# A change to a kernel

A Trainium2 kernel in Tile for eight cores. Each change is traced through the code before it is run; then its result is given, and at the end why.

## The inputs

From the reference program:

~~~python
kernel_name = 'mk_adj_ffn_d1_adj_r2_ac410e'
~~~

The reference program's inputs, by name, type and shape, before any split over the cores:

~~~text
x: bfloat16 [1354, 512]
adj: bfloat16 [1354, 1354]
L0_gnn_weight: bfloat16 [512, 512]
L0_gnn_bias: bfloat16 [512]
L0_ffn_norm_w: bfloat16 [512]
L0_ffn_w_macro: bfloat16 [4, 512]
L0_ffn_w_micro: bfloat16 [4, 2, 512]
L0_ffn_w1: bfloat16 [8, 1024, 512]
L0_ffn_w2: bfloat16 [8, 512, 1024]
~~~

## The kernel

This version passes the check below.

~~~python
import concourse.bass as bass
from concourse import mybir
BF = mybir.dt.bfloat16
F32 = mybir.dt.float32
I32 = mybir.dt.int32
ACT = mybir.ActivationFunctionType
OP = mybir.AluOpType
AX = mybir.AxisListType
ET = mybir.EngineType
G8 = [list(range(8))]
N, D, E, F = 1354, 512, 8, 1024
T, C = 85, 64
TP = 86
JT = [128] * 10 + [74]
EULER = 2.718281828459045
DAS = (384, 256)
LATE = (3, 1)
PCS = ((0,), (1,), (2, 3))
NC = 33
OFF = 172
def first_row(nc, eng, pid):
    row = eng.snap(pid * 170 - ((pid + 1) // 8) * 6)
    return nc.s_assert_within(row, 0, 1184, skip_runtime_bounds_check_because="the core index is 0 to 7")
def input_shard_spec():
    return {}
def kernel(tc, ins, outs):
    nc = tc.nc
    PSUM = bass.MemoryType.PSUM
    with (
        tc.tile_pool(name="sb", bufs=1) as sb,
        tc.tile_pool(name="mm", bufs=4, space=PSUM) as pmm,
        tc.tile_pool(name="mp", bufs=2, space=PSUM) as pmp,
        tc.tile_pool(name="zt", bufs=2, space=PSUM) as pzt,
        tc.manual_schedule(engines={ET.PE, ET.DVE, ET.Activation, ET.Pool, ET.SP}),
    ):
        body(nc, tc, ins, outs, sb, pmm, pmp, pzt)
def body(nc, tc, ins, outs, sb, pmm, pmp, pzt):
    x, adj = ins["x"], ins["adj"]
    wg, bg = ins["L0_gnn_weight"], ins["L0_gnn_bias"]
    nw, wma, wmi = ins["L0_ffn_norm_w"], ins["L0_ffn_w_macro"], ins["L0_ffn_w_micro"]
    w1, w2 = ins["L0_ffn_w1"], ins["L0_ffn_w2"]
    out = outs[0]
    pe, dve, act, pool = nc.tensor, nc.vector, nc.scalar, nc.gpsimd
    def mm():
        return pmm.tile([128, 512], F32, name="mm", tag="mm")
    def tpt():
        return pmm.tile([128, 1024], BF, name="tpt", tag="mm")
    def mpt():
        return pmp.tile([128, 512], F32, name="mp", tag="mp")
    def ztt():
        return pzt.tile([128, 512], F32, name="zt", tag="zt")
    def mat(o, lhsT, rhs, start, stop):
        pe.matmul(o, lhsT=lhsT, rhs=rhs, start=start, stop=stop, skip_group_check=True)
    pact = act.partition_id()
    xa = sb.tile([128, 11, D], BF, name="xa")
    adjr = sb.tile([T, 2, N], BF, name="adjr")
    xo = sb.tile([T, 2, D], BF, name="xo")
    wgs = sb.tile([128, 4, D], BF, name="wgs")
    r13 = sb.tile([13, D], BF, name="r13")
    wb = sb.tile([2, D], BF, name="wb")
    cs = sb.tile([2, 2 * T], BF, name="cs")
    w1n = sb.tile([128, 8, D], BF, name="w1n")
    w2n = sb.tile([128, 4, F], BF, name="w2n")
    def load_x(eng, a, b):
        eng.dma_start(out=xa[:, a:b, :], in_=x[a * 128 : b * 128, :].rearrange("(t p) d -> p t d", p=128))
    load_x(nc.sync, 0, 2)
    load_x(nc.sync, 2, 4)
    pw = nc.sync.snap(nc.sync.partition_id())
    load_x(nc.sync, 8, 10)
    load_x(nc.sync, 6, 8)
    nc.sync.dma_start(out=xa[:74, 10, :], in_=x[1280:1354, :])
    rs_s = first_row(nc, nc.sync, pw)
    nc.sync.dma_start(out=xo[:], in_=x[bass.ds(rs_s, 170), :].rearrange("(p h) d -> p h d", h=2))
    nc.sync.dma_start(out=wgs[:], in_=wg[:, :].rearrange("(k p) d -> p k d", p=128))
    nc.sync.dma_start(out=w1n[:], in_=w1[bass.ds(pw, 1), :, :].rearrange("o (t p) d -> p (o t) d", p=128))
    nc.sync.dma_start(out=w2n[:], in_=w2[bass.ds(pw, 1), :, :].rearrange("o (t p) f -> p (o t) f", p=128))
    rs_a = first_row(nc, act, pact)
    act.dma_start(out=adjr[:], in_=adj[bass.ds(rs_a, 170), :].rearrange("(p h) j -> p h j", h=2))
    load_x(act, 4, 6)
    zero = sb.tile([128, D], BF, name="zero")
    dve.memset(zero[:], 0.0)
    ident = sb.tile([128, 128], BF, name="ident")
    pool.memset(ident[:], 0.0)
    pool.affine_select(out=ident[:], in_=ident[:], compare_op=OP.not_equal, fill=1.0, base=0,
                       pattern=[[-1, 128]], channel_multiplier=1)
    eps5 = sb.tile([128, 1], F32, name="eps5")
    pool.memset(eps5[:], 1e-5)
    pool.dma_start(out=r13[0:4, :], in_=wma[:, :])
    pool.dma_start(out=r13[4:12, :], in_=wmi[:, :, :].rearrange("g e d -> (g e) d"))
    pool.dma_start(out=r13[12:13, :], in_=nw[:].unsqueeze(0))
    pool.dma_start(out=wb[1:2, :], in_=bg[:].unsqueeze(0))
    eps6 = sb.tile([128, 1], F32, name="eps6")
    pool.memset(eps6[:], 1e-6)
    pool.memset(cs[:], 1.0)
    ones = sb.tile([128, 170], BF, name="ones")
    pool.memset(ones[:], 1.0)
    omean = sb.tile([128, 128], BF, name="omean")
    pool.memset(omean[:], -1.0 / D)
    tri = sb.tile([T, T], BF, name="tri")
    pool.affine_select(out=tri[:], in_=ones[:T, :T], compare_op=OP.is_ge, fill=0.0, base=0,
                       pattern=[[1, T]], channel_multiplier=-1)
    pool.affine_select(out=tri[:], in_=tri[:], compare_op=OP.not_equal, fill=OFF + 1.0, base=0,
                       pattern=[[1, T]], channel_multiplier=-1)
    iot = sb.tile([T, C], BF, name="iot")
    pool.iota(iot[:], pattern=[[1, C]], base=OFF + 1, channel_multiplier=0, allow_small_or_imprecise_dtypes=True)
    tie = sb.tile([T, 4, 4], F32, name="tie")
    pool.memset(tie[:], 0.0)
    pool.affine_select(out=tie[:], in_=tie[:], compare_op=OP.is_gt, fill=1e-37, base=0,
                       pattern=[[1, 4], [-1, 4]], channel_multiplier=0)
    eul = sb.tile([T, 2, 8], F32, name="eul")
    pool.memset(eul[:], EULER)
    wf = [sb.tile([128, 4, NC], F32, name=f"wf{L}") for L in range(2)]
    wxh = [sb.tile([128, 4, NC], BF, name=f"wxh{L}") for L in range(2)]
    wxl = [sb.tile([128, 4, NC], BF, name=f"wxl{L}") for L in range(2)]
    pool.memset(wf[0][:, :, 32:33], -1.0 / D)
    pool.memset(wf[1][:, :, 32:33], 0.0)
    def router_w(L, base):
        g4 = base[:, :, 0:4]
        e2 = base[:, :, 4:12].rearrange("p k (g e) -> p k g e", e=2)
        pool.tensor_tensor(wf[L][:, :, 0:16].rearrange("p k (g h) -> p k g h", g=4), g4.unsqueeze(2).to_broadcast([128, 4, 4, 4]),
                           g4.unsqueeze(3).to_broadcast([128, 4, 4, 4]), OP.subtract)
        pool.tensor_tensor(wf[L][:, :, 16:20], e2[:, :, :, 0], e2[:, :, :, 1], OP.subtract)
        pool.tensor_copy(wf[L][:, :, 20:32], base)
        pool.tensor_copy(wxh[L][:], wf[L][:])
        pool.tensor_tensor(wxl[L][:], wf[L][:], wxh[L][:], OP.subtract)
    warm = sb.tile([128, 1], F32, name="warm")
    act.activation(warm[:], eps5[:], ACT.Sqrt)
    def pe_warm_on(w, n):
        for i in range(n):
            mat(w[:, 64:512], zero[:, 0:128], zero[:, 64:512], False, True)
    def pe_warm(n):
        w = ztt()
        for i in range(n):
            mat(w[:], zero[:, 0:128], zero[:], True, True)
    st = sb.tile([128, 11, 6], F32, name="st")
    mv = sb.tile([128, 11, 2], F32, name="mv")
    acc = sb.tile([128, 11, 2], F32, name="acc")
    junk = sb.tile([128, D], BF, name="junk")
    rst = sb.tile([128, 11], F32, name="rst")
    adjS = sb.tile([128, 11, 2 * T], BF, name="adjS")
    def stats(j):
        P = JT[j]
        dve.bn_stats(st[:P, j, :], xa[:P, j, :])
        dve.bn_aggr(mv[:P, j, :], st[:P, j, :])
    def stats_act(j):
        P = JT[j]
        act.activation(junk[:P, :], xa[:P, j, :], ACT.Identity, scale=1.0 / D, accum_out=acc[:P, j, 0:1])
        act.activation(junk[:P, :], xa[:P, j, :], ACT.Square, scale=D ** -0.5, accum_out=acc[:P, j, 1:2])
    def var_dve(j):
        P = JT[j]
        dve.tensor_tensor(acc[:P, j, 0:1], acc[:P, j, 0:1], acc[:P, j, 0:1], OP.mult)
        dve.tensor_tensor(mv[:P, j, 1:2], acc[:P, j, 1:2], acc[:P, j, 0:1], OP.subtract)
    def sqrt(j0, j1):
        P = JT[j0]
        act.activation(rst[:P, j0:j1], mv[:P, j0:j1, 1], ACT.Sqrt, bias=eps5[:P, :])
    def recip(j0, j1):
        P = JT[j0]
        dve.reciprocal(rst[:P, j0:j1], rst[:P, j0:j1])
    adj_bank = {}
    def adj_tr(t, a, b):
        for j in range(a, b):
            P = JT[j]
            for h in range(2):
                o = ((j - a) * 2 + h) * TP
                adj_bank[j] = t, o - h * TP
                pe.transpose(t[:P, o : o + T], adjr[:, h, j * 128 : j * 128 + P], ident[:T, :T])
    def evac(eng, *js):
        for j in js:
            P = JT[j]
            t, o = adj_bank[j]
            src = t[:P, o : o + 2 * TP].rearrange("p (h t) -> p h t", t=TP)[:, :, 0:T]
            dst = adjS[:P, j, :].rearrange("p (h t) -> p h t", h=2)
            if eng is act:
                act.activation(dst, src, ACT.Identity, scale=rst[:P, j : j + 1])
            else:
                dve.tensor_scalar(dst, src, rst[:P, j : j + 1], None, OP.mult)
    ax = [mm(), mm()]
    def ax_mm(*js):
        for j in js:
            P = JT[j]
            for k in range(4):
                mat(ax[k // 2][:, (k % 2) * 170 : (k % 2) * 170 + 170], xa[:P, j, k * 128 : (k + 1) * 128],
                    adjS[:P, j], j == 0 and k % 2 == 0, j == 7)
    pe_warm(10)
    stats(0)
    stats(1)
    stats(2)
    stats_act(3)
    sqrt(0, 3)
    var_dve(3)
    recip(0, 3)
    adj_tr(pmp.tile([128, 1024], BF, name="at0", tag="mp"), 0, 5)
    adj_tr(pmp.tile([128, 1024], BF, name="at1", tag="mp"), 5, 10)
    adj_tr(tpt(), 10, 11)
    evac(act, 0, 1, 2)
    stats(4)
    stats(5)
    stats_act(9)
    sqrt(3, 6)
    ax_mm(0, 1, 2)
    pe_warm(2)
    xtp = [ztt(), ztt()]
    for db in range(4):
        o = (db % 2) * 170
        for h in range(2):
            mat(xtp[db // 2][:, o + h * T : o + h * T + T], xo[:, h, db * 128 : (db + 1) * 128], ident[:T, :T], db % 2 == 0 and h == 0, False)
    wrT = sb.tile([128, 4, 13], F32, name="wrT")
    wrf = sb.tile([128, 4, 12], F32, name="wrf")
    t = tpt()
    for k in range(4):
        pe.transpose(t[:, k * 14 : k * 14 + 13], r13[:, k * 128 : (k + 1) * 128], ident[:13, :13])
    stats(8)
    recip(3, 6)
    evac(act, 3, 4, 5)
    stats(6)
    var_dve(9)
    dve.tensor_copy(wrT[:], t[:, 0:56].rearrange("p (k c) -> p k c", c=14)[:, :, 0:13])
    pool.tensor_tensor(wrf[:], wrT[:, :, 0:12], wrT[:, :, 12:13].to_broadcast([128, 4, 12]), OP.mult)
    wnh = sb.tile([128, 4, 24], BF, name="wnh")
    pool.tensor_copy(wnh[:, :, 0:12], wrf[:])
    pool.tensor_tensor(wnh[:, :, 12:24], wrf[:], wnh[:, :, 0:12], OP.subtract)
    sqrt(8, 10)
    sqrt(6, 7)
    ax_mm(3, 4, 5)
    stats(10)
    recip(8, 10)
    recip(6, 7)
    evac(act, 8)
    sqrt(10, 11)
    evac(act, 9, 6)
    stats(7)
    sqrt(7, 8)
    wcm = pmp.tile([128, 512], F32, name="wcm", tag="mp")
    for k in range(4):
        mat(wcm[0:1, :], omean[:, 0:1], wgs[:, k, :], k == 0, k == 3)
    wm = pmm.tile([128, 512], F32, name="wm", tag="mm")
    for k in range(4):
        mat(wm[:, 0:24], omean[:], wnh[:, k, :], k == 0, k == 3)
    ax_mm(8, 9, 6)
    recip(10, 11)
    evac(dve, 10)
    recip(7, 8)
    evac(dve, 7)
    ax_mm(10, 7)
    wms = sb.tile([128, 24], F32, name="wms")
    wc = sb.tile([128, 4, 12], F32, name="wc")
    dve.tensor_copy(wms[:], wm[:, 0:24])
    pool.tensor_tensor(wms[:, 0:12], wms[:, 0:12], wms[:, 12:24], OP.add)
    pool.tensor_tensor(wc[:], wrf[:], wms[:, 0:12].unsqueeze(1).to_broadcast([128, 4, 12]), OP.add)
    router_w(0, wc[:])
    router_w(1, wrf[:])
    w1T = sb.tile([128, 4, F], BF, name="w1T")
    w2T = sb.tile([128, 8, D], BF, name="w2T")
    def w_tr(i, t):
        if i < 4:
            for f in range(8):
                pe.transpose(t[:, f * 128 : (f + 1) * 128], w1n[:, f, i * 128 : (i + 1) * 128], ident[:])
        else:
            f0 = 2 * (i - 4)
            for f in range(2):
                for k in range(4):
                    pe.transpose(t[:, f * 512 + k * 128 : f * 512 + (k + 1) * 128],
                                 w2n[:, k, (f0 + f) * 128 : (f0 + f + 1) * 128], ident[:])
    def w_out(i, t, eng):
        f0 = 2 * (i - 4)
        dst = w1T[:, i, :] if i < 4 else w2T[:, f0 : f0 + 2, :].rearrange("p f d -> p (f d)")
        if eng is act:
            act.copy(dst, t[:])
        else:
            eng.tensor_copy(dst, t[:])
    axT = sb.tile([128, 4, 2 * T], BF, name="axT")
    act.copy(axT[:, 0:2, :].rearrange("p k t -> p (k t)"), ax[0][:, 0:340])
    dve.tensor_copy(axT[:, 2:4, :].rearrange("p k t -> p (k t)"), ax[1][:, 0:340])
    act.copy(wb[0:1, :], wcm[0:1, :])
    wt0 = tpt()
    w_tr(0, wt0)
    w_out(0, wt0, act)
    cm = mm()
    for db in range(4):
        o = (db % 2) * 170
        for k in range(4):
            mat(xtp[db // 2][:, o : o + 170], wgs[:, k, db * 128 : (db + 1) * 128], axT[:, k, :], False, False)
        if db == 0:
            for k in range(4):
                mat(cm[0:1, 0:170], ones[:, 0:1], axT[:, k, :], k == 0, k == 3)
            dve.tensor_copy(cs[0:1, :], cm[0:1, 0:170])
        if db % 2:
            for d2 in (db - 1, db):
                o = (d2 % 2) * 170
                mat(xtp[db // 2][:, o : o + 170], wb[:, d2 * 128 : (d2 + 1) * 128], cs[:], False, True)
    sel_st = [dict(), dict()]
    def evac_zT(L, zt):
        s = sel_st[L]
        s["zT"] = sb.tile([128, 4, 2 * T], BF, name=f"zT{L}")
        return s["zT"]
    def logits(L, lg, ks, first, last):
        zT = sel_st[L]["zT"]
        for k in ks:
            for h in range(2):
                for w in (wxh, wxl):
                    mat(lg[:T, h * 64 : h * 64 + NC], zT[:, k, h * T : (h + 1) * T], w[L][:, k, :],
                        first and k == ks[0] and h == 0 and w is wxh, last and k == ks[-1] and w is wxl)
    def select(L, lg, early, after):
        s = sel_st[L]
        lm = s["lm"] = sb.tile([T, 2, 13], F32, name=f"lm{L}")
        df = sb.tile([T, 2, 4, 4], F32, name=f"df{L}")
        rank = sb.tile([T, 2, 4], F32, name=f"rank{L}")
        sel = sb.tile([T, 2, 4, 2], F32, name=f"sel{L}")
        mask = sb.tile([T, 2, 4, 2], BF, name=f"mask{L}")
        lgv = lg[:T, 0:128].rearrange("p (h c) -> p h c", h=2)
        dve.tensor_tensor(df[:], lgv[:, :, 0:16].rearrange("p h (g e) -> p h g e", g=4),
                          tie[:].unsqueeze(1).to_broadcast([T, 2, 4, 4]), OP.is_ge)
        dve.tensor_scalar(sel[:, :, :, 0], lgv[:, :, 16:20], 0.0, None, OP.is_ge)
        dve.tensor_reduce(rank[:], df[:], AX.X, OP.add)
        dve.tensor_scalar(sel[:, :, :, 1], lgv[:, :, 16:20], 0.0, None, OP.is_lt)
        early()
        dve.scalar_tensor_tensor(mask[:], rank[:].unsqueeze(3).to_broadcast([T, 2, 4, 2]), 2.0, sel[:], OP.is_lt, OP.mult)
        dve.tensor_copy(lm[:], lgv[:, :, 20:33])
        mk = mask[:].rearrange("p h g e -> p h (g e)")
        cum = mm()
        mat(cum[:T, 0:8], tri[:], mk[:, 0, :], True, True)
        mat(cum[:T, 8:16], tri[:], mk[:, 1, :], True, False)
        mat(cum[:T, 8:16], ones[:T, :T], mk[:, 0, :], False, True)
        S = sb.tile([T, 2, 4, 8, 16], BF, name=f"S{L}")
        for h in range(2):
            mat(cum[:T, 16:24], ones[:T, :T], mk[:, h, :], h == 0, h == 1)
        s["cnt"] = sb.tile([1, 1], I32, name=f"cnt{L}")
        s["cnts"] = sb.tile([1, 8], I32, name=f"cnts{L}")
        after()
        l = lm[:, :, 0:4]
        m = lm[:, :, 4:12].rearrange("p h (g e) -> p h g e", e=2)
        s.update(l=l, m=m, rank=rank, sel=sel, S=S, cum=cum, mk=mk, pos=cum[:T, 0:16].rearrange("p (h e) -> p h e", h=2))
    def onehot(L, h, eng=dve, s0=0, s1=4):
        s = sel_st[L]
        sh = [T, s1 - s0, 8, 16]
        eng.tensor_tensor(s["S"][:, h, s0:s1], s["pos"][:, h, :].unsqueeze(1).unsqueeze(3).to_broadcast(sh),
                          iot[:].rearrange("p (s c) -> p s c", c=16)[:, s0:s1].unsqueeze(2).to_broadcast(sh), OP.is_equal)
    def dispatch(L, zn, during):
        s = sel_st[L]
        s["zn"] = zn
        s["cums"] = sb.tile([T, 24], F32, name=f"cums{L}")
        dve.tensor_copy(s["cums"][:], s["cum"][:T, 0:24])
        s["over"] = sb.tile([T, 2, 8], F32, name=f"over{L}")
        dve.tensor_reduce(s["cnt"][:], s["cums"][0:1, 16:24], AX.X, OP.max)
        dve.tensor_copy(s["cnts"][:], s["cums"][0:1, 16:24])
        S = s["S"]
        cp = [mm() for k in range(4)]
        comp = [sb.tile([128, 8, len(ks), 4, 16], BF, name=f"comp{L}{i}") for i, ks in enumerate(PCS)]
        recv = [sb.tile([128, 8, len(ks), C], BF, name=f"recv{L}{i}") for i, ks in enumerate(PCS)]
        with tc.collective(replica_groups=G8, shared_outs=[r[:] for r in recv], sems=len(PCS)) as cc:
            for k in range(4):
                mat(cp[k][:], zn[0][:, k * 128 : (k + 1) * 128], S[:, 0].rearrange("p s e c -> p (s e c)"), True, False)
            for k in range(4):
                mat(cp[k][:], zn[1][:, k * 128 : (k + 1) * 128], S[:, 1].rearrange("p s e c -> p (s e c)"), False, True)
            n = []
            for i, ks in enumerate(PCS):
                for kk, k in enumerate(ks):
                    src = cp[k][:].rearrange("p (s e c) -> p e s c", s=4, e=8)
                    nws = wrT[:, k, 12:13]
                    if k % 2:
                        dve.tensor_scalar(comp[i][:, :, kk], src, nws, None, OP.mult)
                    else:
                        act.activation(comp[i][:, :, kk], src, ACT.Identity, scale=nws)
                n.append(cc.remote_dma_broadcast_einops(recv[i][:].rearrange("p r k c -> p r (k c)"),
                                                      comp[i][:].rearrange("p e k s c -> p e (k s c)"),
                                                      remote_sem=cc.sems[i], rearrange="R p S f -> S p R f"))
            for i in range(len(PCS)):
                cc.wait_inc(cc.sems[i], n[i], acquire=[recv[i][:]])
            during()
        return recv
    def weights(L, r):
        s = sel_st[L]
        l, m, rank, sel, S = s["l"], s["m"], s["rank"], s["sel"], s["S"]
        dve.tensor_scalar(s["over"][:].rearrange("p h e -> p (h e)"), s["cums"][:, 0:16], float(OFF + C), None, OP.is_gt)
        mx = sb.tile([T, 2], F32, name=f"mx{L}")
        ex = sb.tile([T, 2, 4], F32, name=f"ex{L}")
        sm = sb.tile([T, 2], F32, name=f"sm{L}")
        um = sb.tile([T, 2, 4], F32, name=f"um{L}")
        ue = sb.tile([T, 2, 4, 2], F32, name=f"ue{L}")
        cw = sb.tile([T, 2, 8], F32, name=f"cw{L}")
        ud = sb.tile([T, 2, 4], F32, name=f"ud{L}")
        rb = lambda n: r.unsqueeze(2).to_broadcast([T, 2, n])
        dve.tensor_reduce(mx[:], l, AX.X, OP.max)
        dve.tensor_reduce(um[:], m, AX.X, OP.max)
        dve.tensor_tensor(ex[:], l, mx[:].unsqueeze(2).to_broadcast([T, 2, 4]), OP.subtract)
        dve.tensor_tensor(ue[:], m, um[:].unsqueeze(3).to_broadcast([T, 2, 4, 2]), OP.subtract)
        dve.tensor_tensor(ex[:], ex[:], rb(4), OP.mult)
        dve.tensor_tensor(ue[:], ue[:], r.unsqueeze(2).unsqueeze(3).to_broadcast([T, 2, 4, 2]), OP.mult)
        pool.tensor_tensor(ex[:], eul[:, :, 0:4], ex[:], OP.pow)
        pool.tensor_tensor(ue[:].rearrange("p h g e -> p h (g e)"), eul[:], ue[:].rearrange("p h g e -> p h (g e)"), OP.pow)
        dve.tensor_reduce(sm[:], ex[:], AX.X, OP.add)
        dve.reciprocal(sm[:], sm[:])
        dve.tensor_tensor(ex[:], ex[:], sm[:].unsqueeze(2).to_broadcast([T, 2, 4]), OP.mult)
        dve.scalar_tensor_tensor(ex[:], rank[:], 2.0, ex[:], OP.is_lt, OP.mult)
        dve.tensor_reduce(sm[:], ex[:], AX.X, OP.add)
        dve.tensor_scalar(sm[:], sm[:], 1e-9, None, OP.add)
        dve.reciprocal(sm[:], sm[:])
        dve.tensor_tensor(ex[:], ex[:], sm[:].unsqueeze(2).to_broadcast([T, 2, 4]), OP.mult)
        dve.tensor_reduce(um[:], ue[:], AX.X, OP.add)
        dve.reciprocal(um[:], um[:])
        dve.tensor_scalar(ud[:], um[:], 1e-9, None, OP.add)
        dve.reciprocal(ud[:], ud[:])
        dve.tensor_tensor(um[:], um[:], ud[:], OP.mult)
        dve.tensor_tensor(ex[:], ex[:], um[:], OP.mult)
        dve.tensor_tensor(cw[:].rearrange("p h (g e) -> p h g e", e=2), ex[:].unsqueeze(3).to_broadcast([T, 2, 4, 2]), sel[:], OP.mult)
        Sw = sb.tile([T, 2, 4, 8, 16], BF, name=f"Sw{L}")
        for h in range(2):
            dve.tensor_tensor(Sw[:, h], S[:, h], cw[:, h, :].unsqueeze(1).unsqueeze(3).to_broadcast([T, 4, 8, 16]), OP.mult)
        s["Sw"], s["cw"] = Sw, cw
    a1T = sb.tile([128, 4, F], BF, name="oa1T")
    a2T = sb.tile([128, 8, D], BF, name="oa2T")
    def overflow(L, acc):
        s = sel_st[L]
        EALL = [ET.PE, ET.DVE, ET.Activation, ET.SP, ET.Pool]
        n = nc.values_load(s["cnt"][0:1, 0:1], engines=[ET.PE, ET.DVE, ET.Activation, ET.SP, ET.Pool],
                           skip_runtime_bounds_check_because="only compared")
        with tc.If(n > C, preferred_fallthrough_block=False):
            cwo = sb.tile([T, 8, 2], F32, name=f"cwo{L}")
            zT = sb.tile([128, 4, 2, T], BF, name=f"ozT{L}")
            a1, a2 = w1n, w2n
            oh = sb.tile([128, 8, 2 * T], BF, name=f"oh{L}")
            oy = sb.tile([T, D], F32, name=f"oy{L}")
            dve.tensor_tensor(cwo[:].rearrange("p e h -> p h e"), s["cw"][:], s["over"][:], OP.mult)
            t = pzt.tile([128, 1024], BF, name="ot", tag="zt")
            for k in range(4):
                for h in range(2):
                    pe.transpose(t[:, (k * 2 + h) * TP : (k * 2 + h) * TP + T], s["zn"][h][:, k * 128 : (k + 1) * 128], ident[:T, :T])
            for k in range(4):
                dve.tensor_scalar(zT[:, k], t[:, k * 2 * TP : (k * 2 + 2) * TP].rearrange("p (h t) -> p h t", t=TP)[:, :, 0:T],
                                  wrT[:, k, 12:13], None, OP.mult)
            with tc.For_i(0, 8) as e:
                ne = nc.values_load(s["cnts"][0:1, bass.ds(e, 1)], engines=EALL, skip_runtime_bounds_check_because="only compared")
                with tc.If(ne > C, preferred_fallthrough_block=False):
                    nc.sync.dma_start(out=a1[:], in_=w1[bass.ds(e, 1), :, :].rearrange("o (t p) d -> p (o t) d", p=128))
                    nc.sync.dma_start(out=a2[:], in_=w2[bass.ds(e, 1), :, :].rearrange("o (t p) f -> p (o t) f", p=128))
                    for k in range(4):
                        t = pzt.tile([128, 1024], BF, name="ot", tag="zt")
                        for f in range(8):
                            pe.transpose(t[:, f * 128 : (f + 1) * 128], a1[:, f, k * 128 : (k + 1) * 128], ident[:])
                        act.copy(a1T[:, k, :], t[:])
                    for f in range(0, 8, 2):
                        t = pzt.tile([128, 1024], BF, name="ot", tag="zt")
                        for i in range(2):
                            for k in range(4):
                                pe.transpose(t[:, i * 512 + k * 128 : i * 512 + (k + 1) * 128], a2[:, k, (f + i) * 128 : (f + i + 1) * 128], ident[:])
                        act.copy(a2T[:, f : f + 2, :].rearrange("p f d -> p (f d)"), t[:])
                    for f in range(8):
                        hp = ztt()
                        for k in range(4):
                            mat(hp[:, 0:170], a1T[:, k, f * 128 : (f + 1) * 128], zT[:, k].rearrange("p h t -> p (h t)"), k == 0, k == 3)
                        act.activation(oh[:, f, :], hp[:, 0:170], ACT.Silu)
                    for h in range(2):
                        yp = mpt()
                        for f in range(8):
                            mat(yp[:T, :], oh[:, f, h * T : (h + 1) * T], a2T[:, f, :], f == 0, f == 7)
                        dve.tensor_scalar(oy[:], yp[:T, :], cwo[:, bass.ds(e, 1), h], None, OP.mult)
                        dve.tensor_tensor(acc[:, h, :], acc[:, h, :], oy[:], OP.add)
    def make_P(L):
        s = sel_st[L]
        Pm = sb.tile([128, 4, 2, T], BF, name=f"Pm{L}")
        t = tpt()
        for ss in range(4):
            for h in range(2):
                o = (ss * 2 + h) * TP
                pe.transpose(t[:, o : o + T], s["Sw"][:, h, ss].rearrange("p e c -> p (e c)"), ident[:T, :T])
        dve.tensor_copy(Pm[:].rearrange("p s h t -> p (s h) t"), t[:, 0 : 8 * TP].rearrange("p (j t) -> p j t", t=TP)[:, :, 0:T])
        s["Pm"] = Pm
    def mlp_h(L, recv, mid):
        hT = sb.tile([128, 8, 4, 8, 16], BF, name=f"hT{L}")
        NB = 4
        def part(f, i, hp):
            for kk, k in enumerate(PCS[i]):
                mat(hp[:], w1T[:, k, f * 128 : (f + 1) * 128], recv[i][:, :, kk, :], k == 0, k == 3)
        def evac(f, hp):
            act.activation(hT[:, f].rearrange("p s r c -> p r s c"), hp[:].rearrange("p (r s c) -> p r s c", r=8, s=4), ACT.Silu)
        hps = [mm() for f in range(NB)]
        for i in range(len(PCS)):
            for f in range(NB):
                part(f, i, hps[f])
                if i == len(PCS) - 1:
                    evac(f, hps[f])
        for f in range(NB, 8):
            hp = mm()
            for i in range(len(PCS)):
                part(f, i, hp)
            evac(f, hp)
            if f == 5:
                mid()
        return hT
    def mlp_y(L, hT, mid, late, more=()):
        DA = DAS[L]
        yr = [sb.tile([128, 4, w], BF, name=f"yr{L}{i}") for i, w in enumerate((DA, D - DA))]
        ys = [sb.tile([128, 4, w], BF, name=f"ys{L}{i}") for i, w in enumerate((DA, D - DA))]
        def pieces(cc):
            n = [0, 0]
            for i, (c0, c1) in enumerate(((0, DA), (DA, D))):
                for s in range(4):
                    yp = mm()
                    for f in range(8):
                        mat(yp[:, 0 : c1 - c0], hT[:, f, s].rearrange("p r c -> p (r c)"), w2T[:, f, c0:c1], f == 0, f == 7)
                    if s % 2:
                        dve.tensor_copy(ys[i][:, s, :], yp[:, 0 : c1 - c0])
                    else:
                        act.copy(ys[i][:, s, :], yp[:, 0 : c1 - c0])
                    if i == 0 and s == 1:
                        mid()
                    if i == 1 and s == LATE[L]:
                        cc.wait_inc(cc.sems[0], n[0], acquire=[yr[0][:]])
                        late(cc, yr, 0)
                n[i] = cc.remote_dma_broadcast_einops(yr[i][:], ys[i][:], remote_sem=cc.sems[i], rearrange="R (S c) s d -> S (R c) s d")
            cc.wait_inc(cc.sems[1], n[1], acquire=[yr[1][:]])
            late(cc, yr, 1)
        with tc.collective(replica_groups=G8, shared_outs=[yr[0][:], yr[1][:], *more], sems=2 + len(more)) as cc:
            pieces(cc)
        return yr
    zT = evac_zT(0, xtp)
    dve.tensor_copy(zT[:, 0:2, :].rearrange("p k t -> p (k t)"), xtp[0][:, 0:340])
    zq = sb.tile([128, 4, 2 * T], BF, name="zq")
    def squares(k0, k1):
        act.activation(zq[:, k0:k1, :], zT[:, k0:k1, :], ACT.Square)
    squares(0, 2)
    act.copy(zT[:, 2:4, :].rearrange("p k t -> p (k t)"), xtp[1][:, 0:340])
    squares(2, 4)
    x1p = pmp.tile([128, 1024], BF, name="x1p", tag="mp")
    lg = mm()
    def x1_tr(ks):
        for k in ks:
            for h in range(2):
                pe.transpose(x1p[:T, h * D + k * 128 : h * D + (k + 1) * 128], zT[:, k, h * T : (h + 1) * T], ident[:])
    def sum_squares():
        sq = mm()
        for h in range(2):
            for k in range(4):
                mat(sq[:T, h : h + 1], zq[:, k, h * T : (h + 1) * T], ones[:, 0:1], k == 0 and h == 0, k == 3)
        return sq
    x1_tr((0, 1))
    logits(0, lg, (0, 1), True, False)
    logits(0, lg, (2, 3), False, True)
    sq = sum_squares()
    x1_tr((2, 3))
    wt = [None, pzt.tile([128, 1024], BF, name="wt1", tag="zt"), pzt.tile([128, 1024], BF, name="wt2", tag="zt"),
          pmp.tile([128, 1024], BF, name="wt3", tag="mp")]
    x1s = sb.tile([T, 2, D], BF, name="x1s")
    m2 = sb.tile([T, 2], F32, name="m20")
    rq = sb.tile([T, 2, 2], F32, name="rq")
    eps11 = sb.tile([T, 1], F32, name="eps11")
    pool.memset(eps11[:], 1e-11)
    nmr = sb.tile([T, 2, 2], F32, name="nmr")
    def early0():
        nm = lg[:T, 0:128].rearrange("p (h c) -> p h c", h=2)[:, :, 32]
        dve.tensor_copy(nmean[:], nm)
        dve.tensor_tensor(m2[:], nmean[:], nmean[:], OP.mult)
        dve.scalar_tensor_tensor(m2[:], sq[:T, 0:2], 1.0 / D, m2[:], OP.mult, OP.subtract)
        act.activation(rq[:, 1, :], m2[:], ACT.Sqrt, scale=1.0 + 1e-6, bias=eps11[:])
    def after0():
        dve.reciprocal(rq[:, 1, :], rq[:, 1, :])
        dve.tensor_tensor(nmr[:, 1, :], rq[:, 1, :], nmean[:], OP.mult)
        for i in range(1, 3):
            w_tr(i, wt[i])
    nmean = sb.tile([T, 2], F32, name="nmean")
    select(0, lg, early0, after0)
    onehot(0, 0)
    rs1, rr = rq[:, 0, :], rq[:, 1, :]
    zn = [sb.tile([T, D], BF, name=f"zn0{h}") for h in range(2)]
    for h in range(2):
        act.activation(zn[h][:], x1p[:T, h * D : (h + 1) * D], ACT.Identity, bias=nmr[:, 1, h : h + 1], scale=rr[:, h : h + 1])
    onehot(0, 1)
    act.activation(rq[:, 0, :], m2[:], ACT.Sqrt, bias=eps5[:T, :])
    w_out(1, wt[1], dve)
    w_out(2, wt[2], act)
    zh = sb.tile([T, 2, D], BF, name="zh")
    mp, ztp = [], []
    def during0():
        act.activation(warm[:], eps5[:], ACT.Silu)
        w_tr(3, wt[3])
        w_out(3, wt[3], dve)
        for i, pl, tg in ((4, pzt, "zt"), (5, pmm, "mm"), (6, pmm, "mm"), (7, pmm, "mm")):
            t = pl.tile([128, 1024], BF, name=f"wt{i}", tag=tg)
            w_tr(i, t)
            w_out(i, t, act if i in (7,) else dve)
        act.copy(x1s[:].rearrange("p h d -> p (h d)"), x1p[:T, :])
        dve.reciprocal(rq[:, 0, :], rq[:, 0, :])
        dve.tensor_tensor(nmr[:, 0, :], rq[:, 0, :], nmean[:], OP.mult)
        dve.tensor_scalar(zh[:, 0, :], x1s[:, 0, :], rs1[:, 0:1], nmr[:, 0, 0:1], OP.mult, OP.add)
        dve.tensor_scalar(zh[:, 1, :], x1s[:, 1, :], rs1[:, 1:2], nmr[:, 0, 1:2], OP.mult, OP.add)
    def mid0():
        mp.extend([mpt(), mpt()])
        ztp.extend([ztt(), ztt()])
        for h in range(2):
            mat(mp[h][:T, :], ident[:T, :T], zh[:, h, :], True, False)
        for db in range(4):
            for h in range(2):
                o = (db % 2) * 170 + h * T
                mat(ztp[db // 2][:, o : o + T], zh[:, h, db * 128 : (db + 1) * 128], ident[:T, :T], db % 2 == 0 and h == 0, False)
    recv = dispatch(0, zn, during0)
    weights(0, rr)
    hT = mlp_h(0, recv, lambda: overflow(0, zh))
    act.activation(warm[:], eps5[:], ACT.Sqrt)
    yr = mlp_y(0, hT, lambda: (mid0(), make_P(0)), lambda cc, yr, i: None)
    Pm = sel_st[0]["Pm"]
    zT = evac_zT(1, ztp)
    lg = mm()
    r1 = sb.tile([T, 2], F32, name="r1")
    nA = DAS[0] // 128
    def mixT(i):
        for db in range(4):
            if (db >= nA) != i:
                continue
            o = (db % 2) * 170
            dl = db - nA if i else db
            for s in range(4):
                mat(ztp[db // 2][:, o : o + 170], yr[i][:, s, dl * 128 : (dl + 1) * 128],
                    Pm[:, s].rearrange("p h t -> p (h t)"), False, s == 3)
        for d2 in range(2):
            ks = [db for db in (2 * d2, 2 * d2 + 1) if (db >= nA) == i]
            if ks:
                o = (ks[0] % 2) * 170
                act.copy(zT[:, ks[0] : ks[-1] + 1, :].rearrange("p k t -> p (k t)"), ztp[d2][:, o : o + 170 * len(ks)])
    def mix(i, h):
        c0, c1 = ((0, DAS[0]), (DAS[0], D))[i]
        for s in range(4):
            mat(mp[h][:T, c0:c1], Pm[:, s, h, :], yr[i][:, s, :], False, s == 3)
    mixT(0)
    squares(0, nA)
    mixT(1)
    squares(nA, 4)
    logits(1, lg, range(0, 4), True, True)
    mix(0, 0)
    sq = ztt()
    for h in range(2):
        for k in range(4):
            mat(sq[:T, h : h + 1], zq[:, k, h * T : (h + 1) * T], ones[:, 0:1], k == 0 and h == 0, k == 3)
    act.activation(r1[:], sq[:T, 0:2], ACT.Sqrt, scale=1.0 / D, bias=eps6[:T, :])
    mix(1, 0)
    zn = [sb.tile([T, D], BF, name=f"zn1{h}") for h in range(2)]
    def znorm(h):
        act.activation(zn[h][:], mp[h][:T, :], ACT.Identity, scale=r1[:, h : h + 1])
    def after1():
        mix(0, 1)
        mix(1, 1)
        dve.reciprocal(r1[:], r1[:])
    select(1, lg, lambda: None, after1)
    znorm(0)
    onehot(1, 0)
    znorm(1)
    onehot(1, 1)
    xz = sb.tile([T, 2, D], F32, name="xz")
    def during1():
        act.activation(warm[:], eps5[:], ACT.Silu)
        pe_warm(3)
        for h in range(2):
            dve.tensor_tensor(xz[:, h, :], mp[h][:T, :], x1s[:, h, :], OP.add)
    recv = dispatch(1, zn, during1)
    weights(1, r1[:])
    overflow(1, xz)
    hT = mlp_h(1, recv, lambda: None)
    cols = ((0, DAS[1]), (DAS[1], D))
    ob = [sb.tile([T, 2, c1 - c0], BF, name=f"ob{c0}") for c0, c1 in cols]
    og = [sb.tile([T, 8, 2, cols[0][1]], BF, name="og0")] + [sb.tile([T, 8, D - DAS[1]], BF, name=f"og1{h}") for h in range(2)]
    def tail(cc, yr, i):
        c0, c1 = cols[i]
        Pm = sel_st[1]["Pm"]
        for h in range(2):
            mo = mpt()
            for s in range(4):
                mat(mo[:T, 0 : c1 - c0], Pm[:, s, h, :], yr[i][:, s, :], s == 0, s == 3)
            dve.tensor_tensor(ob[i][:, h, :], mo[:T, 0 : c1 - c0], xz[:, h, c0:c1], OP.add)
            if i == 1:
                n = cc.remote_dma_broadcast_einops(og[1 + h][:], ob[i][:, h, :], remote_sem=cc.sems[3 + h], repeat="R p d -> S p R d")
                cc.wait_inc(cc.sems[3 + h], n, acquire=[og[1 + h][:]])
        if i == 0:
            n = cc.remote_dma_broadcast_einops(og[0][:], ob[0][:], remote_sem=cc.sems[2], repeat="R p h d -> S p R h d")
            cc.wait_inc(cc.sems[2], n, acquire=[og[0][:]])
    mlp_y(1, hT, lambda: make_P(1), tail, [g[:] for g in og])
    many = out[0:1190, :].rearrange("(b p h) d -> h p b d", b=7, h=2)
    rest = out[1190:1354, :].rearrange("(p h) d -> p h d", h=2)
    c0, c1 = cols[0]
    nc.sync.dma_start(out=many[0, :, :, c0:c1], in_=og[0][:, 0:7, 0, :])
    act.dma_start(out=many[1, :, :, c0:c1], in_=og[0][:, 0:7, 1, :])
    nc.sync.dma_start(out=rest[:, :, c0:c1], in_=og[0][3:T, 7])
    c0, c1 = cols[1]
    for h in range(2):
        e = (act, nc.sync)[h]
        e.dma_start(out=many[h, :, :, c0:c1], in_=og[1 + h][:, 0:7, :])
        e.dma_start(out=rest[:, h, c0:c1], in_=og[1 + h][3:T, 7, :])
~~~

## The check

Each version is built for the chip and then run in the instruction-level simulator with its race detector on. The run must end, and the outputs must be finite and agree with the reference within bounds. A version can fail by a data race, a semaphore race, a deadlock, NaN or inf, wrong values, a read of memory that it has not written, or a refusal by the build. The simulator fills memory that was never written with NaN and refuses most reads of bytes that still belong to an earlier tile. Tile gives a tile its slot at its first write; tiles of one tag take their slots in the order in which the code first writes them, while other ready work may be reordered; a deadlock over slots is found when the kernel is built.

## Change 1, to the kernel above

~~~diff
--- before.py
+++ after.py
@@ -128,6 +128,9 @@
     def pe_warm_on(w, n):
         for i in range(n):
             mat(w[:, 64:512], zero[:, 0:128], zero[:, 64:512], False, True)
+    def pe_warm_to(w, n):
+        for i in range(n):
+            mat(w[:], zero[:, 0:128], zero[:], True, True)
     def pe_warm(n):
         w = ztt()
         for i in range(n):
@@ -335,14 +338,16 @@
         sh = [T, s1 - s0, 8, 16]
         eng.tensor_tensor(s["S"][:, h, s0:s1], s["pos"][:, h, :].unsqueeze(1).unsqueeze(3).to_broadcast(sh),
                           iot[:].rearrange("p (s c) -> p s c", c=16)[:, s0:s1].unsqueeze(2).to_broadcast(sh), OP.is_equal)
-    def dispatch(L, zn, during):
-        s = sel_st[L]
-        s["zn"] = zn
+    def counts(L):
+        s = sel_st[L]
         s["cums"] = sb.tile([T, 24], F32, name=f"cums{L}")
         dve.tensor_copy(s["cums"][:], s["cum"][:T, 0:24])
         s["over"] = sb.tile([T, 2, 8], F32, name=f"over{L}")
         dve.tensor_reduce(s["cnt"][:], s["cums"][0:1, 16:24], AX.X, OP.max)
         dve.tensor_copy(s["cnts"][:], s["cums"][0:1, 16:24])
+    def dispatch(L, zn, during):
+        s = sel_st[L]
+        s["zn"] = zn
         S = s["S"]
         cp = [mm() for k in range(4)]
         comp = [sb.tile([128, 8, len(ks), 4, 16], BF, name=f"comp{L}{i}") for i, ks in enumerate(PCS)]
@@ -533,11 +538,15 @@
             for k in range(4):
                 mat(sq[:T, h : h + 1], zq[:, k, h * T : (h + 1) * T], ones[:, 0:1], k == 0 and h == 0, k == 3)
         return sq
+    wrm = mm()
     x1_tr((0, 1))
     logits(0, lg, (0, 1), True, False)
+    pe_warm_to(wrm, 1)
     logits(0, lg, (2, 3), False, True)
+    pe_warm_to(wrm, 1)
     sq = sum_squares()
     x1_tr((2, 3))
+    pe_warm_to(wrm, 2)
     wt = [None, pzt.tile([128, 1024], BF, name="wt1", tag="zt"), pzt.tile([128, 1024], BF, name="wt2", tag="zt"),
           pmp.tile([128, 1024], BF, name="wt3", tag="mp")]
     x1s = sb.tile([T, 2, D], BF, name="x1s")
@@ -565,6 +574,7 @@
     for h in range(2):
         act.activation(zn[h][:], x1p[:T, h * D : (h + 1) * D], ACT.Identity, bias=nmr[:, 1, h : h + 1], scale=rr[:, h : h + 1])
     onehot(0, 1)
+    counts(0)
     act.activation(rq[:, 0, :], m2[:], ACT.Sqrt, bias=eps5[:T, :])
     w_out(1, wt[1], dve)
     w_out(2, wt[2], act)
@@ -644,6 +654,7 @@
     onehot(1, 0)
     znorm(1)
     onehot(1, 1)
+    counts(1)
     xz = sb.tile([T, 2, D], F32, name="xz")
     def during1():
         act.activation(warm[:], eps5[:], ACT.Silu)
~~~

### Trace

1. The hunks in diff order:
 - `pe_warm_to(w, n)` is added: n matmuls of `zero` into all of a given tile, start and stop both True.
 - `dispatch` is split. The copy of `cum` to `cums`, the `over` tile, and the writes of `cnt` and `cnts` move to `counts(L)`.
 - `wrm = mm()` is one more tile of PSUM tag "mm" (four slots). It is written once after each half of `logits(0, ...)` and twice after `x1_tr((2, 3))`.
 - `counts(0)` follows `onehot(0, 1)`, ahead of the Sqrt and the two `w_out` calls.
 - `counts(1)` follows `onehot(1, 1)`.

2. Operands of the added matmul. `zero` is [128, 512] BF16, filled by `dve.memset(zero[:], 0.0)` near the top. The stationary operand is `zero[:, 0:128]`, the moving one has 512 columns, and the output is [128, 512] F32, which is 2048 bytes. The Trainium skill's PSUM page limits a matmul output to one 2 KiB bank, and 512 fp32 fills exactly one. The output is finite zero, and nothing reads it.

3. Does start=True damage the open accumulation in `lg`? The first `pe_warm_to(wrm, 1)` falls between k = 1 and k = 2 of the logits, while `lg` holds partial sums. The same page says that `first_mm` clears written-bits only over the bank it writes and its quadrants. `wrm` is a separate live tile from `lg`, and each is a full bank, so the bits of `lg` survive and `logits(0, lg, (2, 3), False, True)` adds as before. `sq` and `x1p` also have their own banks.

4. Slots of tag "mm", by first write. The `adj_tr` 10 tile, `ax[0]`, `ax[1]` and the `r13` transpose tile fill the four. `wm` is written before `evac(dve, 10)`, but the `r13` tile is already released by the `wrT` copy, so a slot exists. `wt0` takes the slot freed by `evac(dve, 10)`. `cm` and `lg` take slots freed by the `wms` copy or by the two `axT` copies.

5. Can `wrm` as tile 9 block? Ahead of its first write stand `lg`, in use, and `wt0`, `cm`, `ax[0]` and `ax[1]`, whose last readers are `w_out(0, wt0, act)`, the `cs` copy and the `axT` copies. All of these come earlier in the code and need nothing later on PE. `sq` is tile 10 and `cum` tile 11. With `lg`, `wrm`, `sq` and `cum` live there are four tiles for four slots, so none waits on a later instruction.

6. Then `cp[0]` to `cp[3]` need all four slots. `wrm` ends with its second pair of PE writes, before `select`. `lg` ends at the `lm` copy in `select`. `sq` ends at the `m2` step in `early0`. `cum` ends at its last DVE reader, now `counts(0)`. Each precedes the `cp` matmuls in code and waits on no `cp` result. The later `wt5` to `wt7`, `x1p` and the zt tiles follow as before, so no cycle forms.

7. Does `counts(0)` read all it needs? `cum[:T, 0:24]` is written in `select`: columns 0:8, 8:16 and 16:24, the last with h = 0 then h = 1. All precede `after()`. `cnt` and `cnts` are put in `s` before `after()`, and `cum` enters `s` through `s.update`. Thus each key exists. For L=0 the copy comes after both `onehot` calls; for L=1 only the `xz` tile call lies between the old and new places.

8. Consumers of the moved writes. `weights` reads `cums` and writes `over`; it runs after `dispatch`, hence after `counts`. `overflow` loads `cnt` and `cnts` later still. `dispatch` itself now uses only `zn` and `S`, with `S` reassigned from `s`. No name is left undefined, and the SBUF tiles are the same ones with one first write each.

9. Neighbours on DVE: `onehot(0, 1)`, then the `cums` copy, reduce and copy, then `w_out(1, wt[1], dve)`. Reduce reads `cums` just written on the same engine. The Vector page says queue order alone does not make that safe, but these are ordinary tile accesses whose dependency is traced from the `cums` tile. `cum`'s bank has no PE writer at that time, its last matmul being before `onehot`.

10. Weighing: the riskiest new access is the full-bank start=True write to `wrm` inside the `lg` accumulation. It is closed by `wrm = mm()`, its own bank while `lg` is live, with the released predecessors in step 5. No fault was found, so a pass is the forecast.

Verdict before the run: it passes the check (chance of passing: 95 in 100).

### Result

The version passed the check.

## Why change 1 passed

A near version read memory that it had not written, or went out of bounds:

~~~text
concourse.bass_interp.WorkerFailure: Worker process crashed during simulation: 1 (exit code 1), 2 (exit code 1), 3 (exit code 1), 4 (exit code 1), 5 (exit code 1), 6 (exit code 1), 7 (exit code 1), 8 (exit code 1)
Worker 1 raised RuntimeError: Attempt to read data for psum tensor mm_415 (id: 17) accessed memory that's potentially conflicting with
- mm_183 (line 45, id: 2)
(The other workers' errors are in this exception's `raised`, and on stderr.)
~~~

From that version to this one:

~~~diff
--- before.py
+++ after.py
@@ -129,4 +129,7 @@
         for i in range(n):
             mat(w[:, 64:512], zero[:, 0:128], zero[:, 64:512], False, True)
+    def pe_warm_to(w, n):
+        for i in range(n):
+            mat(w[:], zero[:, 0:128], zero[:], True, True)
     def pe_warm(n):
         w = ztt()
@@ -539,10 +542,10 @@
     x1_tr((0, 1))
     logits(0, lg, (0, 1), True, False)
-    pe_warm_on(wrm, 1)
+    pe_warm_to(wrm, 1)
     logits(0, lg, (2, 3), False, True)
-    pe_warm_on(wrm, 1)
+    pe_warm_to(wrm, 1)
     sq = sum_squares()
     x1_tr((2, 3))
-    pe_warm_on(wrm, 2)
+    pe_warm_to(wrm, 2)
     wt = [None, pzt.tile([128, 1024], BF, name="wt1", tag="zt"), pzt.tile([128, 1024], BF, name="wt2", tag="zt"),
           pmp.tile([128, 1024], BF, name="wt3", tag="mp")]
~~~

The easiest break was the first write into `wrm`. It is about the ninth "mm" tile on four slots, so its bank was used by earlier tiles, and their matmuls may have left written-bits set. The PSUM page says a matmul with `first_mm` clears the bits over its bank and overwrites, while one without it adds where a bit is set, and so depends on old contents.

The line that keeps it right is `mat(w[:], zero[:, 0:128], zero[:], True, True)`: start is True and all 512 columns are written, so no old byte enters.

The near version called `pe_warm_on(wrm, 1)`, which passes start as False over `w[:, 64:512]`. Its message reports an attempt to read `mm_415` in memory "potentially conflicting with" `mm_183`. `mm_415` is likely `wrm` and `mm_183` likely an earlier tile of that slot; the message does not name the instruction. That an accumulating write counts as a read comes from the message together with the PSUM page. The only printed differences are the new helper and its three calls.

`wrm` is read by nothing, so wrong sums there would reach no output; on a chip this is not run. The bits of `lg` survive because `wrm = mm()` is another bank while `lg` is live.

The trace in hindsight. The forecast was right. Step 3, with step 5, decided it: `wrm` holds its own bank beside `lg`, and its slot is released by earlier readers. Steps 7 to 9 correctly closed the move of `counts`. The gap is in steps 2 and 3: start=True was tested only as a danger to `lg`. The stale contents of the slot that `wrm` inherits, the point on which the near version failed, were never asked about, although step 5 lists the earlier tiles. The pass settles the slot order and the moved counts for the simulator. No step rested on left-out lines.

To carry over. When a PSUM tile from a shared tag is added for dummy matmuls, check that its first matmul has start=True and touches every quadrant of the bank that later ones write, since a matmul without such a start before it may add to an earlier tile's bytes, even if nobody reads the result.
